# A change to a kernel

A Trainium2 kernel in raw Bass. Each change is traced through the code before it is run; then its result is given, and at the end why.

## The inputs

From the reference program:

~~~python
kernel_name = 'mk_adj_resnorm_d2_adj_128_bf9c23'
~~~

The reference program's inputs, by name, type and shape:

~~~text
x: float32 [8192, 128]
adj: float32 [8192, 8192]
L0_gnn_kernel: float32 [128, 128]
L0_gnn_bias: float32 [128]
L0_gnn_beta: float32 [8192]
L1_gnn_edge_index: int32 [2, 100]
L1_gnn_L: float32 [2, 2]
L1_gnn_mass: float32 [8192]
L1_gnn_evals0: float32 [64]
L1_gnn_evals1: float32 [128]
L1_gnn_diffusion_time: float32 [2, 128]
~~~

## The kernel

This version passes the check below.

~~~python
from contextlib import ExitStack
import concourse.bass as bass
from concourse import mybir
F32 = mybir.dt.float32
F32R = mybir.dt.float32r
ALU = mybir.AluOpType
ACT = mybir.ActivationFunctionType
AX = mybir.AxisListType
P = 128
N = 8192
F = 128
W = 512
TILES = N // P
BLOCKS = N // W
SUB = W // P
CHUNK = SUB * W
HALF = CHUNK // 2
RAW = 8
SPLIT = 4
LEAD = 3
HELD = 2
EPS = 1e-5
LATER = RAW - HELD - LEAD
BODY = [("A", c) for c in range(HELD)]
for i in range(BLOCKS - LEAD - HELD):
    BODY += [("A", HELD + i), ("T", LEAD + i)] if HELD + i < BLOCKS - LATER else [("T", LEAD + i)]
BODY += [("A", c) for c in range(BLOCKS - LEAD, BLOCKS - LATER)]
BODY += [("T", t) for t in range(BLOCKS - HELD, BLOCKS)]
BODY += [("A", BLOCKS - 3), ("T", 0), ("A", BLOCKS - 2), ("A", BLOCKS - 1)] + [("T", t) for t in range(1, LEAD)]
LAST_BODY = [("A", c) for c in range(HELD)]
for i in range(BLOCKS - LEAD - HELD):
    LAST_BODY += [None if i < LEAD else ("A", HELD + i - LEAD), ("T", LEAD + i)]
LAST_BODY += [("T", t) for t in range(BLOCKS - HELD, BLOCKS)]
LAST_BODY += [("A", c) for c in range(BLOCKS - (RAW - HELD), BLOCKS)]
assert BODY.index(("T", BLOCKS - HELD)) == LAST_BODY.index(("T", BLOCKS - HELD)) and len(LAST_BODY) == len(BODY)
L = len(BODY)
assert L == 2 * BLOCKS and BODY.index(("T", BLOCKS - HELD)) + RAW == L and L % RAW == 0
GAP_HEAD = RAW - HELD - LEAD
HEAD = BLOCKS + GAP_HEAD + LEAD
PASSES = BLOCKS - 2
LAST = HEAD + PASSES * L
TAIL = LAST + L
FINAL = TAIL + BLOCKS
ITEMS = [("T", t) for t in range(BLOCKS)] + [None] * GAP_HEAD + [("T", t) for t in range(LEAD)]
ITEMS += BODY * PASSES + LAST_BODY
ITEMS += [("A", c) for c in range(BLOCKS)] + [("Z", g) for g in range(BLOCKS * BLOCKS)]
def is_loaded(n):
    return ITEMS[n] is not None and not (ITEMS[n][0] == "A" and ITEMS[n][1] < HELD)
def is_turned(item):
    return item[0] == "T" and item[1] >= BLOCKS - HELD
LOADS = [sum(is_loaded(n) for n in range(at % RAW, at + 1, RAW)) for at in range(len(ITEMS))]
def running(marks):
    counts, count = [], 0
    for mark in marks:
        count += bool(mark)
        counts.append(count)
    return counts
STEPS = running(item is not None and item[0] == "T" and not is_turned(item) for item in ITEMS)
GPSIMD_LOW = {("A", c) for c in (1, 14, 15)}
BY_GPSIMD = [h == 1 and n < TAIL and ITEMS[n] in GPSIMD_LOW for n in range(len(ITEMS)) for h in range(2)]
LOW_GPSIMD = running(BY_GPSIMD)
LOW_VECTOR = running(ITEMS[u // 2] is not None and not BY_GPSIMD[u] for u in range(len(BY_GPSIMD)))
def missing_after(n):
    count = 0
    while n + 1 + count < len(ITEMS) and ITEMS[n + 1 + count] is None:
        count += 1
    return count
def build(nc, adj_t, adj_n, x_tiles, x_blocks, beta_mass, gnn_kernel, bias, evals0, evals1, times, x1_store, out):
    with ExitStack() as ctx:
        def sb(name, shape, dt=F32):
            return ctx.enter_context(nc.sbuf_tensor(name, shape, dt))
        def pb(name, shape):
            return ctx.enter_context(nc.psum_tensor(name, shape, F32))
        def sem(name):
            return ctx.enter_context(nc.semaphore(name))
        raw = sb("raw", [P, RAW, CHUNK])
        hi = sb("hi", [P, SPLIT, HALF], F32R)
        lo = sb("lo", [P, SPLIT, HALF], F32R)
        w_hi = sb("w_hi", [P, TILES * F], F32R)
        w_lo = sb("w_lo", [P, TILES * F], F32R)
        spec = sb("spec", [P, N])
        y_hi = sb("y_hi", [P, W], F32R)
        y_lo = sb("y_lo", [P, W], F32R)
        xi = sb("xi", [P, W])
        work = sb("work", [P, W])
        rows = sb("rows", [P, 2 * W])
        held_sums = sb("held_sums", [P, SUB, HELD])
        unused = sb("unused", [P, W], mybir.dt.bfloat16)
        k_sb = sb("k_sb", [P, F])
        bias_sb = sb("bias_sb", [P, F])
        ident = sb("ident", [P, P])
        ones = sb("ones", [P, 1])
        t_sb = sb("t_sb", [P, 2])
        bm = sb("bm", [P, 2 * SUB])
        e0 = xi[:, 0:TILES]
        e1 = xi[:, TILES:TILES + P]
        deg = sb("deg", [P, SUB])
        deg_held = sb("deg_held", [P, SUB])
        inv = sb("inv", [P, SUB])
        stats = sb("stats", [P, SUB, 6])
        mean = sb("mean", [P, SUB])
        gap = sb("gap", [P, SUB])
        var = sb("var", [P, SUB])
        root = sb("root", [P, SUB])
        quot = sb("quot", [P, SUB])
        rstd = sb("rstd", [P, SUB])
        shift = sb("shift", [P, SUB])
        res_t = spec[:, 0:2 * W].rearrange("p (b w) -> p b w", b=2)
        x1_in = spec[:, 2 * W:4 * W].rearrange("p (b w) -> p b w", b=2)
        fin = spec[:, 4 * W:6 * W].rearrange("p (b w) -> p b w", b=2)
        acc = pb("acc", [P, W])
        part = pb("part", [P, 2, W])
        turned = pb("turned", [P, 4, W])
        kout = pb("kout", [P, W])
        degp = turned[:, 3, 0:SUB]
        acc_end = [acc, kout]
        s_raw = [sem(f"s_raw{i}") for i in range(RAW)]
        s_hi = sem("s_hi")
        s_lo = sem("s_lo")
        s_lo_pool = sem("s_lo_pool")
        s_half = sem("s_half")
        s_rows = sem("s_rows")
        s_x = [sem(f"s_quarter{i}") for i in range(4)]
        s_whi = sem("s_whi")
        s_wlo = sem("s_wlo")
        s_zero = sem("s_zero")
        s_deg = sem("s_deg")
        s_share = sem("s_share")
        s_held = sem("s_held")
        s_xb = sem("s_xb")
        s_turn = sem("s_turn")
        s_evals = sem("s_evals")
        s_const = sem("s_const")
        s_ones = sem("s_ones")
        s_ident = sem("s_ident")
        s_negt = sem("s_negt")
        s_exp = sem("s_exp")
        s_xi = sem("s_xi")
        s_diag = sem("s_diag")
        s_agg = sem("s_agg")
        s_aggc = sem("s_aggc")
        s_kout = sem("s_kout")
        s_dve = sem("s_dve")
        s_var = sem("s_var")
        s_root = sem("s_root")
        s_y = sem("s_y")
        s_x1 = sem("s_x1")
        s_added = sem("s_added")
        s_norm = sem("s_norm")
        s_xn = sem("s_xn")
        s_yhi = sem("s_yhi")
        s_coef = sem("s_coef")
        s_zt = sem("s_zt")
        s_zhi = sem("s_zhi")
        s_zlo = sem("s_zlo")
        s_res = sem("s_res")
        s_rt = sem("s_rt")
        s_x1in = [sem("s_x1in0"), sem("s_x1in1")]
        s_sum = sem("s_sum")
        s_fin = sem("s_fin")
        s_out = sem("s_out")
        CONSTS = 3
        CHAIN = 11
        CHAIN_END = 8
        FEATURES_AT = BODY.index(("T", 0)) - 1
        CHAIN_AT = L - 4, L - 3, L - 2
        BIAS_AT = FEATURES_AT
        TURN_AT, SUM_AT, ROOT_AT, OUT_AT = 3, 6, 8, 11
        Z_TURN, Z_SPLIT = 11, 14
        out_blocks = out.rearrange("(b k p) f -> b p k f", k=SUB, p=P)
        block = ctx.enter_context(nc.Block())
        def landed(eng, q, m):
            per_pass = 0 if isinstance(m, int) else LOADS[q + L] - LOADS[q]
            eng.wait_ge(s_raw[q % RAW], m * (16 * per_pass) + 16 * LOADS[q])
        def halves(q, m, h):
            return m * (2 * L) + 2 * q + h + 1
        def turns(q, m, h):
            count = sum(item is not None and is_turned(item) for item in ITEMS[:q])
            return m * (2 * HELD) + 2 * count + h + 1
        def wait_low(eng, q, m, h):
            u = 2 * q + h
            done, counts = (s_lo_pool, LOW_GPSIMD) if BY_GPSIMD[u] else (s_lo, LOW_VECTOR)
            per_pass = 0 if isinstance(m, int) else counts[u + 2 * L] - counts[u]
            eng.wait_ge(done, m * per_pass + counts[u])
        def step_for(q, h):
            return 1 + (2 * missing_after(q) if h else 0)
        @block.sync
        def _(sp):
            def load(src, index, q, m):
                in_loop = not isinstance(m, int)
                before = (q + L if in_loop else q) - RAW
                while before >= 0 and ITEMS[before] is None:
                    before -= RAW
                if before >= 0:
                    u = 2 * before + 1
                    if ITEMS[before][0] == "T":
                        done, count, per_pass = s_rows, 2 * STEPS[before], 2 * (BLOCKS - HELD)
                    elif BY_GPSIMD[u]:
                        done, count, per_pass = s_lo_pool, LOW_GPSIMD[u], len(GPSIMD_LOW)
                    elif before < TAIL:
                        done, count, per_pass = s_lo, LOW_VECTOR[u], 2 * L - len(GPSIMD_LOW)
                    else:
                        done, count, per_pass = s_lo, LOW_VECTOR[u], 2 * L
                    sp.wait_ge(done, m * per_pass + count - per_pass if in_loop else count)
                sp.dma_start(raw[:, q % RAW, :], src[bass.ds(index, 1), :, :].rearrange("a p n -> p (a n)"))\
                  .then_inc(s_raw[q % RAW], 16)
            def load_step(t, block_at, q, m):
                if t < BLOCKS - HELD:
                    load(adj_t, block_at + t + HELD, q, m)
                else:
                    load(adj_n, block_at + t + HELD - BLOCKS, q, m)
            for n in range(HEAD):
                if n < 4:
                    quarter = slice(n * N // 4, (n + 1) * N // 4)
                    sp.dma_start(spec[:, quarter], x_tiles[:, quarter]).then_inc(s_x[n], 16)
                if ITEMS[n] is not None:
                    load_step(ITEMS[n][1], BLOCKS * (n >= BLOCKS), n, 0)
            def one_pass(order, q0, m, block_at):
                for q, item in enumerate(order):
                    if item is None:
                        continue
                    kind, t = item
                    if kind == "A":
                        if t >= HELD:
                            load(adj_n, block_at + t, q0 + q, m)
                    else:
                        load_step(t, block_at + (BLOCKS if t >= LEAD else 2 * BLOCKS), q0 + q, m)
            one_pass(BODY, HEAD, 0, 0)
            with sp.Fori(1, PASSES) as m:
                one_pass(BODY, HEAD, m, m * BLOCKS)
            one_pass(LAST_BODY, LAST, 0, PASSES * BLOCKS)
            for c in range(HELD, BLOCKS):
                load(adj_n, (BLOCKS - 1) * BLOCKS + c, TAIL + c, 0)
            def final(q0, m, first):
                for g in range(BLOCKS):
                    load(adj_t, m * (2 * BLOCKS) + first + g, q0 + g, m)
            final(FINAL, 0, 0)
            with sp.Fori(0, (BLOCKS - 2) // 2) as m:
                final(FINAL + BLOCKS, m, BLOCKS)
                final(FINAL + 2 * BLOCKS, m, 2 * BLOCKS)
            final(FINAL + (BLOCKS - 1) * BLOCKS, 0, (BLOCKS - 1) * BLOCKS)
            sp.wait_ge(s_out, 16 * BLOCKS)
            sp.wait_ge(s_x1, 16 * BLOCKS)
        @block.gpsimd
        def _(pool):
            nc.gpsimd.memset(ones[:, :], 1.0).then_inc(s_ones, 1)
            nc.gpsimd.memset(ident[:, :], 0.0).then_inc(s_ident, 1)
            pool.wait_ge(s_ident, 1)
            nc.gpsimd.affine_select(out=ident[:, :], in_=ident[:, :], compare_op=ALU.not_equal, fill=1.0,
                                    base=0, pattern=[[-1, P]], channel_multiplier=1).then_inc(s_ident, 1)
            def add_rows(t, q, m, s):
                landed(pool, q, m)
                before = m * (2 * (BLOCKS - HELD)) + 2 * (STEPS[q] - 1)
                head = isinstance(m, int) and m + s == 0
                first, second = raw[:, q % RAW, 0:HALF], raw[:, q % RAW, HALF:CHUNK]
                if t == 0:
                    if not head:
                        pool.wait_ge(s_deg, m + s)
                    wait_low(pool, q, m, 1)
                    nc.gpsimd.tensor_tensor(rows[:, :], first, second, ALU.add).then_inc(s_rows, 2)
                    return
                pool.wait_ge(s_rows, before)
                nc.gpsimd.tensor_tensor(rows[:, :], rows[:, :], first, ALU.add).then_inc(s_rows, 1)
                pool.wait_ge(s_rows, before + 1)
                wait_low(pool, q, m, 1)
                if head:
                    pool.wait_ge(s_share, t)
                    nc.gpsimd.tensor_tensor(rows[:, 0:W], rows[:, 0:W], second[:, 0:W], ALU.add).then_inc(s_rows, 1)
                else:
                    nc.gpsimd.tensor_tensor(rows[:, :], rows[:, :], second, ALU.add).then_inc(s_rows, 1)
            def low(q, m):
                pool.wait_ge(s_hi, halves(q, m, 1))
                wait_low(pool, q, m, 0)
                u = 2 * q + 1
                nc.gpsimd.tensor_tensor(lo[:, u % SPLIT, :], raw[:, q % RAW, HALF:CHUNK],
                                        hi[:, u % SPLIT, :].bitcast(F32), ALU.subtract).then_inc(s_lo_pool, 1)
            def add_bias(m, s):
                pool.wait_ge(s_agg, m + s + 1)
                nc.gpsimd.tensor_tensor(xi[:, :].rearrange("p (k f) -> p k f", f=F),
                                        xi[:, :].rearrange("p (k f) -> p k f", f=F),
                                        bias_sb[:, :].unsqueeze(1).to_broadcast([P, SUB, F]), ALU.add).then_inc(s_xb, 1)
            pool.wait_ge(s_const, 16 * CONSTS)
            for n in range(HEAD):
                if ITEMS[n] is not None and not is_turned(ITEMS[n]):
                    add_rows(ITEMS[n][1], n, 0, n // BLOCKS)
                if n == BLOCKS:
                    add_bias(0, 0)
            def one_pass(order, q0, m, s):
                for q, item in enumerate(order):
                    if item is not None and item[0] == "T" and not is_turned(item):
                        t = item[1]
                        add_rows(t, q0 + q, m, s + (0 if t >= LEAD else 1))
                    if item in GPSIMD_LOW:
                        low(q0 + q, m)
                    if q == BIAS_AT:
                        add_bias(m, s)
            with pool.Fori(0, PASSES) as m:
                one_pass(BODY, HEAD, m, 1)
            one_pass(LAST_BODY, LAST, 0, BLOCKS - 1)
            pool.wait_ge(s_exp, 2)
            pool.wait_ge(s_y, BLOCKS)
            for c in range(BLOCKS):
                if c:
                    pool.wait_ge(s_coef, 2 * c)
                nc.gpsimd.tensor_tensor(rows[:, 0:W].rearrange("p (k f) -> p k f", f=P),
                                        e1.unsqueeze(1).to_broadcast([P, SUB, P]),
                                        e0[:, c * SUB:(c + 1) * SUB].unsqueeze(2).to_broadcast([P, SUB, P]),
                                        ALU.mult).then_inc(s_coef, 1)
                pool.wait_ge(s_coef, 2 * c + 1)
                pool.wait_ge(s_added, (BLOCKS - 1) * BLOCKS + c + 2)
                nc.gpsimd.tensor_tensor(spec[:, c * W:(c + 1) * W], rows[:, 0:W], spec[:, c * W:(c + 1) * W],
                                        ALU.mult).then_inc(s_coef, 1)
        @block.scalar
        def _(act):
            act.dma_start(k_sb[:, :], gnn_kernel).then_inc(s_const, 16)
            act.dma_start(bias_sb[:, :], bias.partition_broadcast(P)).then_inc(s_const, 16)
            act.dma_start(t_sb[:, :], times).then_inc(s_const, 16)
            def split(q, m, item, between=None):
                turn = is_turned(item)
                if not turn:
                    landed(act, q, m)
                for h in range(2):
                    if not (isinstance(m, int) and 2 * q + h < SPLIT):
                        act.wait_ge(s_half, halves(q, m, h) - SPLIT)
                    if turn:
                        act.wait_ge(s_turn, turns(q, m, h))
                        src = turned[:, 2 * h:2 * h + 2, :].rearrange("p a w -> p (a w)")
                    else:
                        src = raw[:, q % RAW, h * HALF:(h + 1) * HALF]
                    nc.scalar.activation(hi[:, (2 * q + h) % SPLIT, :], src, ACT.Copy).then_inc(s_hi, step_for(q, h))
                    if h == 0 and between is not None:
                        between()
                    if sums:
                        held_row_sum(m, *sums.pop(0))
                if turn:
                    sums.extend((q, item[1] - BLOCKS + HELD, k) for k in range(SUB))
                    held_row_sum(m, *sums.pop(0))
            sums = []
            def held_row_sum(m, q, i, k):
                before = SUB * sum(item is not None and is_turned(item) for item in ITEMS[:q]) + k
                if before > 0:
                    act.wait_ge(s_held, m * (SUB * HELD) + before)
                nc.scalar.activation(unused[:, :], raw[:, q % RAW, k * W:(k + 1) * W], ACT.Copy,
                                     accum_out=held_sums[:, k, i:i + 1]).then_inc(s_held, 1)
            def load_block(m, s):
                if not (isinstance(m, int) and s + m == 0):
                    act.wait_ge(s_y, m + s)
                act.dma_start(xi[:, :], x_blocks[bass.ds(m + s, 1), :, :].rearrange("a p n -> p (a n)"))\
                   .then_inc(s_xi, 16)
                act.dma_start(bm[:, :], beta_mass[bass.ds(m + s, 1), :, :].rearrange("a p n -> p (a n)"))\
                   .then_inc(s_xi, 16)
            def diag(m, s):
                act.wait_ge(s_xi, m * 32 + 32 * (s + 1))
                if not (isinstance(m, int) and s + m == 0):
                    act.wait_ge(s_x1, m * 16 + 16 * s)
                for k in range(SUB):
                    nc.scalar.activation(work[:, k * P:(k + 1) * P], ident[:, :], ACT.Copy,
                                         scale=bm[:, k:k + 1]).then_inc(s_diag, 1)
            def copy_agg(m, s, bank):
                act.wait_ge(s_agg, m + s + 1)
                nc.scalar.activation(work[:, :], bank, ACT.Copy).then_inc(s_aggc, 1)
            def take_root(m, nth):
                act.wait_ge(s_var, m + nth + 1)
                nc.scalar.activation(root[:, :], var[:, :], ACT.Sqrt).then_inc(s_root, 1)
            def normalise(m, s):
                act.wait_ge(s_norm, m + s + 1)
                for k in range(SUB):
                    cols = slice(k * F, (k + 1) * F)
                    nc.scalar.activation(work[:, cols], work[:, cols], ACT.Identity, scale=rstd[:, k:k + 1],
                                         bias=shift[:, k:k + 1]).then_inc(s_xn, 1)
            def mass_high(m, s, last_a):
                act.wait_ge(s_xn, m * SUB + SUB * (s + 1))
                if last_a is not None:
                    act.wait_ge(s_half, last_a)
                for k in range(SUB):
                    cols = slice(k * F, (k + 1) * F)
                    nc.scalar.activation(y_hi[:, cols], work[:, cols], ACT.Copy, scale=bm[:, SUB + k:SUB + k + 1])\
                      .then_inc(s_yhi, 1)
            def store_x1(m, s):
                act.wait_ge(s_y, m + s + 1)
                act.dma_start(x1_store[bass.ds(m + s, 1), :, :].rearrange("a p n -> p (a n)"), work[:, :])\
                   .then_inc(s_x1, 16)
            load_block(0, 0)
            for n in range(HEAD):
                if n < 4:
                    quarter = slice(n * N // 4, (n + 1) * N // 4)
                    act.wait_ge(s_x[n], 16)
                    nc.scalar.activation(w_hi[:, quarter], spec[:, quarter], ACT.Copy).then_inc(s_whi, 1)
                if ITEMS[n] is not None:
                    split(n, 0, ITEMS[n])
                if 7 <= n < 7 + N // HALF:
                    if n == 7:
                        act.wait_ge(s_wlo, 4)
                    here = spec[:, (n - 7) * HALF:(n - 6) * HALF]
                    nc.scalar.activation(here, here, ACT.Copy, scale=0.0)\
                      .then_inc(s_zero if n < 6 + N // HALF else s_added, 1)
                if n == 4:
                    act.wait_ge(s_ident, 2)
                    diag(0, 0)
                if n == HEAD - 2:
                    copy_agg(0, 0, part[:, 0, :])
            while sums:
                held_row_sum(0, *sums.pop(0))
            take_root(0, 0)
            normalise(0, 0)
            mass_high(0, 0, None)
            def one_pass(order, q0, m, s):
                for q, item in enumerate(order):
                    between = None
                    if q == L - 1 and item == BODY[-1]:
                        between = lambda: mass_high(m, s + 1, halves(q0 + BODY.index(("A", BLOCKS - 1)), m, 1))
                    if item is not None:
                        split(q0 + q, m, item, between)
                    if q == 4:
                        store_x1(m, s)
                        load_block(m, s + 1)
                    if q == 10:
                        diag(m, s + 1)
                    if q == FEATURES_AT + 1:
                        copy_agg(m, s + 1, acc[:, :])
                    if q == L - 3:
                        take_root(m, s + 1)
                    if q == L - 2:
                        normalise(m, s + 1)
                if order is LAST_BODY:
                    mass_high(m, s + 1, halves(q0 + L - 1, m, 1))
                assert not sums
            with act.Fori(0, PASSES) as m:
                one_pass(BODY, HEAD, m, 0)
            one_pass(LAST_BODY, LAST, 0, PASSES)
            def split_z(c):
                act.wait_ge(s_zt, c + 1)
                nc.scalar.activation(w_hi[:, c * W:(c + 1) * W], turned[:, c % 4, :], ACT.Copy).then_inc(s_zhi, 1)
            for e in range(2 * BLOCKS):
                split(TAIL + e, 0, ITEMS[TAIL + e])
                if e == 0:
                    store_x1(0, BLOCKS - 1)
                    act.dma_start(e0, evals0.partition_broadcast(P)).then_inc(s_evals, 16)
                    act.dma_start(e1, evals1.partition_broadcast(P)).then_inc(s_evals, 16)
                if e == 1:
                    act.wait_ge(s_negt, 1)
                    act.wait_ge(s_evals, 32)
                    nc.scalar.activation(e0, e0, ACT.Exp, scale=t_sb[:, 0:1]).then_inc(s_exp, 1)
                    nc.scalar.activation(e1, e1, ACT.Exp, scale=t_sb[:, 1:2]).then_inc(s_exp, 1)
                if 0 <= e - Z_SPLIT < BLOCKS:
                    split_z(e - Z_SPLIT)
            def finish(g, m, j, b):
                if g == 0:
                    if j == 0:
                        act.wait_ge(s_zt, BLOCKS)
                        act.wait_ge(s_x1, 16 * BLOCKS)
                    act.dma_start(x1_in[:, b, :], x1_store[bass.ds(m * 2 + j, 1), :, :]
                                  .rearrange("a p n -> p (a n)")).then_inc(s_x1in[b], 16)
                if g == 1:
                    act.wait_ge(s_half, halves(FINAL + (j + 1) * BLOCKS - 1, m, 1))
                    nc.scalar.activation(res_t[:, b, :], acc_end[b][:, :], ACT.Copy).then_inc(s_res, 1)
                if g == ROOT_AT:
                    take_root(m * 2, BLOCKS + j)
                if g == OUT_AT:
                    act.wait_ge(s_fin, m * 2 + j + 1)
                    act.dma_start(out_blocks[bass.ds(m * 2 + j, 1), :, :, :].rearrange("a p k f -> (a p) k f"),
                                  fin[:, b, :].rearrange("p (k f) -> p k f", f=F)).then_inc(s_out, 16)
                if g == BLOCKS - 1:
                    act.wait_ge(s_out, m * 32 + 16 * (j + 1))
            def final(q0, m, j, b):
                for g in range(BLOCKS):
                    split(q0 + g, m, ("Z", g))
                    finish(g, m, j, b)
            with act.Fori(0, (BLOCKS - 2) // 2) as m:
                final(FINAL + BLOCKS, m, 0, 0)
                final(FINAL + 2 * BLOCKS, m, 1, 1)
            final(FINAL + (BLOCKS - 1) * BLOCKS, 0, BLOCKS - 2, 0)
            for g in range(BLOCKS):
                finish(g, 0, BLOCKS - 1, 1)
        @block.vector
        def _(dve):
            chain = [0]
            def link(ins, base):
                chain[0] += 1
                ins.then_inc(s_dve, 1)
                dve.wait_ge(s_dve, base + chain[0])
            def split(q, m, item, between=None):
                for h in range(2):
                    if h == 1 and between is not None:
                        between()
                    if BY_GPSIMD[2 * q + h]:
                        continue
                    dve.wait_ge(s_hi, halves(q, m, h))
                    if is_turned(item):
                        src = turned[:, 2 * h:2 * h + 2, :].rearrange("p a w -> p (a w)")
                    else:
                        src = raw[:, q % RAW, h * HALF:(h + 1) * HALF]
                    nc.vector.tensor_tensor(lo[:, (2 * q + h) % SPLIT, :], src,
                                            hi[:, (2 * q + h) % SPLIT, :].bitcast(F32), ALU.subtract)\
                      .then_inc(s_lo, 1)
            def add_part(m, s, c, q):
                dve.wait_ge(s_half, halves(q, m, 1))
                if True:
                    dve.wait_ge(s_added, m * BLOCKS + s * BLOCKS + c + 1)
                here = spec[:, (c % BLOCKS) * W:(c % BLOCKS + 1) * W]
                nc.vector.tensor_tensor(here, part[:, c % 2, :], here, ALU.add).then_inc(s_added, 1)
            def statistics(src, base):
                for k in range(SUB):
                    ins = nc.vector.bn_stats(stats[:, k, :], src[:, k * F:(k + 1) * F])
                link(ins, base)
                nc.vector.tensor_tensor(mean[:, :], stats[:, :, 1], stats[:, :, 4], ALU.add)
                nc.vector.tensor_tensor(gap[:, :], stats[:, :, 1], stats[:, :, 4], ALU.subtract)
                link(nc.vector.tensor_tensor(var[:, :], stats[:, :, 2], stats[:, :, 5], ALU.add), base)
                nc.vector.tensor_scalar(mean[:, :], mean[:, :], 0.5, None, ALU.mult)
                nc.vector.tensor_scalar(var[:, :], var[:, :], 1.0 / F, EPS, ALU.mult, ALU.add)
                link(nc.vector.scalar_tensor_tensor(out=quot[:, :], in0=gap[:, :], scalar=0.25, in1=gap[:, :],
                                                    op0=ALU.mult, op1=ALU.mult), base)
                nc.vector.tensor_tensor(var[:, :], var[:, :], quot[:, :], ALU.add).then_inc(s_var, 1)
            def reciprocal_root(m, nth, base):
                dve.wait_ge(s_root, m + nth + 1)
                link(nc.vector.reciprocal(rstd[:, :], root[:, :]), base)
                link(nc.vector.scalar_tensor_tensor(out=quot[:, :], in0=var[:, :], scalar=0.5, in1=rstd[:, :],
                                                    op0=ALU.mult, op1=ALU.mult), base)
                link(nc.vector.scalar_tensor_tensor(out=quot[:, :], in0=root[:, :], scalar=0.5, in1=quot[:, :],
                                                    op0=ALU.mult, op1=ALU.add), base)
                link(nc.vector.reciprocal(rstd[:, :], quot[:, :]), base)
            def centre(dst, src, k):
                return nc.vector.tensor_scalar(dst[:, k * F:(k + 1) * F], src[:, k * F:(k + 1) * F],
                                               mean[:, k:k + 1], rstd[:, k:k + 1], ALU.subtract, ALU.mult)
            def layer0(m, s):
                chain[0] = 0
                base = m * CHAIN + s * CHAIN
                dve.wait_ge(s_deg, m + s + 1)
                dve.wait_ge(s_xi, m * 32 + 32 * (s + 1))
                dve.wait_ge(s_held, m * (SUB * HELD) + SUB * HELD * (s + 1))
                nc.vector.tensor_reduce(deg_held[:, :], held_sums[:, :, :], AX.X, ALU.add)
                link(nc.vector.tensor_tensor(deg[:, :], degp, bm[:, 0:SUB], ALU.add), base)
                link(nc.vector.tensor_tensor(deg[:, :], deg[:, :], deg_held[:, :], ALU.add), base)
                link(nc.vector.reciprocal(inv[:, :], deg[:, :]), base)
            def layer0_sum(m, s):
                base = m * CHAIN + s * CHAIN
                dve.wait_ge(s_kout, m + s + 1)
                dve.wait_ge(s_xb, m + s + 1)
                for k in range(SUB):
                    cols = slice(k * F, (k + 1) * F)
                    ins = nc.vector.scalar_tensor_tensor(out=work[:, cols], in0=kout[:, cols], scalar=inv[:, k:k + 1],
                                                         in1=xi[:, cols], op0=ALU.mult, op1=ALU.add)
                link(ins, base)
                statistics(work, base)
            def layer0_normalise(m, s):
                base = m * CHAIN + s * CHAIN
                reciprocal_root(m, s, base)
                nc.vector.scalar_tensor_tensor(out=shift[:, :], in0=mean[:, :], scalar=-1.0, in1=rstd[:, :],
                                               op0=ALU.mult, op1=ALU.mult).then_inc(s_norm, 1)
            def layer0_mass(m, s):
                dve.wait_ge(s_yhi, m * SUB + SUB * (s + 1))
                for k in range(SUB):
                    cols = slice(k * F, (k + 1) * F)
                    ins = nc.vector.scalar_tensor_tensor(out=y_lo[:, cols], in0=work[:, cols],
                                                         scalar=bm[:, SUB + k:SUB + k + 1],
                                                         in1=y_hi[:, cols].bitcast(F32),
                                                         op0=ALU.mult, op1=ALU.subtract)
                ins.then_inc(s_y, 1)
                assert chain[0] == CHAIN
            LAYER0 = [layer0, layer0_sum, layer0_normalise, layer0_mass]
            dve.wait_ge(s_const, 16 * CONSTS)
            nc.vector.tensor_scalar(t_sb[:, :], t_sb[:, :], -1.0, None, ALU.mult).then_inc(s_negt, 1)
            for n in range(HEAD):
                if n < 4:
                    quarter = slice(n * N // 4, (n + 1) * N // 4)
                    dve.wait_ge(s_whi, n + 1)
                    nc.vector.tensor_tensor(w_lo[:, quarter], spec[:, quarter], w_hi[:, quarter].bitcast(F32),
                                            ALU.subtract).then_inc(s_wlo, 1)
                if ITEMS[n] is not None:
                    split(n, 0, ITEMS[n])
                if 1 <= n < BLOCKS - HELD:
                    tile = raw[:, n % RAW, (SUB - 1) * W:SUB * W]
                    if n == 1:
                        nc.vector.tensor_copy(kout[:, :], tile).then_inc(s_share, 1)
                    else:
                        dve.wait_ge(s_share, n - 1)
                        nc.vector.tensor_tensor(kout[:, :], kout[:, :], tile, ALU.add).then_inc(s_share, 1)
                if n == BLOCKS - 1:
                    dve.wait_ge(s_rows, 2 * (BLOCKS - HELD))
                    dve.wait_ge(s_share, BLOCKS - HELD - 1)
                    nc.vector.tensor_tensor(rows[:, W:2 * W], rows[:, W:2 * W], kout[:, :], ALU.add)\
                      .then_inc(s_share, 1)
            for part_of in LAYER0:
                part_of(0, 0)
            dve.wait_ge(s_zero, N // HALF - 1)
            def one_pass(order, q0, m, s):
                for q, item in enumerate(order):
                    if q in CHAIN_AT:
                        LAYER0[CHAIN_AT.index(q)](m, s + 1)
                    between = None
                    if q == L - 1 and item == BODY[-1]:
                        between = lambda: layer0_mass(m, s + 1)
                    last = order[q - 2] if q >= 2 else None
                    add = last is not None and last[0] == "A"
                    if add and item is not None and item[0] == "A":
                        between = lambda: add_part(m, s, last[1], q0 + q - 2)
                    if item is not None:
                        split(q0 + q, m, item, between)
                    if add and not (item is not None and item[0] == "A"):
                        add_part(m, s, last[1], q0 + q - 2)
                for q in range(len(order) - 2, len(order)):
                    if order[q][0] == "A":
                        add_part(m, s, order[q][1], q0 + q)
                if order is LAST_BODY:
                    layer0_mass(m, s + 1)
            with dve.Fori(0, PASSES) as m:
                one_pass(BODY, HEAD, m, 0)
            one_pass(LAST_BODY, LAST, 0, PASSES)
            for e in range(2 * BLOCKS):
                if 0 <= e - 2 < BLOCKS:
                    split(TAIL + e, 0, ITEMS[TAIL + e], lambda: add_part(0, BLOCKS - 1, e - 2, TAIL + e - 2))
                else:
                    split(TAIL + e, 0, ITEMS[TAIL + e])
                if 0 <= e - Z_SPLIT < BLOCKS:
                    c = e - Z_SPLIT
                    dve.wait_ge(s_zhi, c + 1)
                    nc.vector.tensor_tensor(w_lo[:, c * W:(c + 1) * W], turned[:, c % 4, :],
                                            w_hi[:, c * W:(c + 1) * W].bitcast(F32), ALU.subtract).then_inc(s_zlo, 1)
            def finish(g, m, j, b):
                base = BLOCKS * CHAIN + m * (2 * CHAIN_END) + j * CHAIN_END
                if g == SUM_AT:
                    chain[0] = 0
                    dve.wait_ge(s_rt, m * 2 + j + 1)
                    dve.wait_ge(s_x1in[b], m * 16 + 16 * (j // 2 + 1))
                    link(nc.vector.tensor_tensor(x1_in[:, b, :], turned[:, 2 + b, :], x1_in[:, b, :], ALU.add), base)
                    statistics(x1_in[:, b, :], base)
                if g == ROOT_AT:
                    reciprocal_root(m * 2, BLOCKS + j, base)
                    for k in range(SUB):
                        ins = centre(fin[:, b, :], x1_in[:, b, :], k)
                    ins.then_inc(s_fin, 1)
                    assert chain[0] == CHAIN_END
            def final(q0, m, j, b):
                for g in range(BLOCKS):
                    split(q0 + g, m, ("Z", g))
                    finish(g, m, j, b)
            with dve.Fori(0, (BLOCKS - 2) // 2) as m:
                final(FINAL + BLOCKS, m, 0, 0)
                final(FINAL + 2 * BLOCKS, m, 1, 1)
            final(FINAL + (BLOCKS - 1) * BLOCKS, 0, BLOCKS - 2, 0)
            for g in range(BLOCKS):
                finish(g, 0, BLOCKS - 1, 1)
        @block.tensor
        def _(pe):
            def multiply(dst, left_hi, left_lo, first_tile, q, m, start, stop, ahead=None, between=None):
                for h in range(2):
                    at = (2 * q + h) % SPLIT
                    pe.wait_ge(s_hi, halves(q, m, h))
                    for k in range(2):
                        cols = slice((first_tile + 2 * h + k) * P, (first_tile + 2 * h + k + 1) * P)
                        moving = hi[:, at, k * W:(k + 1) * W]
                        nc.tensor.matmul(dst, left_hi[:, cols], moving, start=(start and h == 0 and k == 0), stop=False)
                        nc.tensor.matmul(dst, left_lo[:, cols], moving, start=False, stop=False)
                    wait_low(pe, q, m, h)
                    for k in range(2):
                        cols = slice((first_tile + 2 * h + k) * P, (first_tile + 2 * h + k + 1) * P)
                        ins = nc.tensor.matmul(dst, left_hi[:, cols], lo[:, at, k * W:(k + 1) * W],
                                               start=False, stop=(stop and h == 1 and k == 1))
                    ins.then_inc(s_half, step_for(q, h))
                    if ahead is not None and is_turned(ahead):
                        turn_half(ahead, q + 2, m, h)
                    if between is not None and h == 0:
                        between()
            def turn_half(item, q, m, h):
                landed(pe, q, m)
                if item[1] > BLOCKS - HELD:
                    wait_low(pe, q - 1, m, h)
                for k in range(2):
                    for b in range(SUB):
                        at = b * W + (2 * h + k) * P
                        turn = nc.tensor.transpose(turned[:, 2 * h + k, b * P:(b + 1) * P],
                                                   raw[:, q % RAW, at:at + P], ident[:, :])
                turn.then_inc(s_turn, 1)
            def first_product(t, q, m, s, bank, ahead=None):
                if t == 0 and not (isinstance(m, int) and m + s < 2):
                    pe.wait_ge(s_aggc, m + s)
                multiply(bank, w_hi, w_lo, SUB * ((t + HELD) % BLOCKS), q, m, t == 0, False, ahead)
                if t == BLOCKS - 1:
                    pe.wait_ge(s_diag, m * SUB + SUB * (s + 1))
                    for k in range(SUB):
                        cols = slice(k * P, (k + 1) * P)
                        ins = nc.tensor.matmul(bank[:, cols], xi[:, cols], work[:, cols],
                                               start=False, stop=(k == SUB - 1))
                    ins.then_inc(s_agg, 1)
                    degree_product(m, s)
            def degree_product(m, s):
                pe.wait_ge(s_rows, m * (2 * (BLOCKS - HELD)) + 2 * (BLOCKS - HELD) * (s + 1))
                if isinstance(m, int) and m + s == 0:
                    pe.wait_ge(s_share, BLOCKS - HELD)
                for k in range(SUB):
                    for a in range(2):
                        ins = nc.tensor.matmul(turned[:, 3, k:k + 1], rows[:, a * W + k * P:a * W + (k + 1) * P],
                                               ones[:, :], start=(a == 0), stop=(a == 1))
                ins.then_inc(s_deg, 1)
            def feature_product(m, s):
                pe.wait_ge(s_aggc, m + s + 1)
                for k in range(SUB):
                    cols = slice(k * P, (k + 1) * P)
                    ins = nc.tensor.matmul(kout[:, k * F:(k + 1) * F], work[:, cols], k_sb[:, :], start=True, stop=True)
                ins.then_inc(s_kout, 1)
            def second_product(c, q, m, s, ahead=None, between=None):
                if c == 0:
                    pe.wait_ge(s_y, m + s + 1)
                if c >= 1:
                    pe.wait_ge(s_added, m * BLOCKS + s * BLOCKS + c)
                multiply(part[:, c % 2, :], y_hi, y_lo, 0, q, m, True, True, ahead, between)
            pe.wait_ge(s_const, 16 * CONSTS)
            pe.wait_ge(s_ones, 1)
            pe.wait_ge(s_ident, 2)
            for n in range(HEAD):
                if ITEMS[n] is None:
                    continue
                t = ITEMS[n][1]
                if n < BLOCKS:
                    pe.wait_ge(s_wlo, max(u + HELD for u in range(n + 1) if u < BLOCKS - HELD) // 4 + 1)
                    first_product(t, n, 0, 0, part[:, 0, :], ITEMS[n + 2] if n + 2 < BLOCKS else None)
                else:
                    first_product(t, n, 0, 1, acc[:, :])
                    if t == 0:
                        feature_product(0, 0)
            def one_pass(order, q0, m, s):
                for q, item in enumerate(order):
                    kind, t = item or (None, None)
                    ahead = order[q + 2] if q + 2 < len(order) else None
                    if item is None:
                        pass
                    elif kind == "A":
                        between = (lambda: feature_product(m, s + 1)) if q == FEATURES_AT else None
                        second_product(t, q0 + q, m, s, ahead, between)
                    elif t >= LEAD:
                        first_product(t, q0 + q, m, s + 1, acc[:, :], ahead)
                    else:
                        first_product(t, q0 + q, m, s + 2, acc[:, :], ahead)
            with pe.Fori(0, PASSES) as m:
                one_pass(BODY, HEAD, m, 0)
            one_pass(LAST_BODY, LAST, 0, PASSES)
            for e in range(2 * BLOCKS):
                if e < BLOCKS:
                    second_product(e, TAIL + e, 0, BLOCKS - 1)
                else:
                    pe.wait_ge(s_zlo, e - BLOCKS + 1)
                    multiply(acc[:, :], w_hi, w_lo, SUB * (e - BLOCKS), TAIL + e, 0,
                             e == BLOCKS, e == 2 * BLOCKS - 1)
                c = e - Z_TURN
                if 0 <= c < BLOCKS:
                    pe.wait_ge(s_coef, 2 * (c + 1))
                    if c >= 4:
                        pe.wait_ge(s_zlo, c - 3)
                    for k in range(SUB):
                        at = c * W + k * P
                        turn = nc.tensor.transpose(turned[:, c % 4, k * P:(k + 1) * P], spec[:, at:at + P], ident[:, :])
                    turn.then_inc(s_zt, 1)
            def finish(g, m, j, b):
                if g == TURN_AT:
                    pe.wait_ge(s_res, m * 2 + j + 1)
                    for k in range(SUB):
                        cols = slice(k * P, (k + 1) * P)
                        turn = nc.tensor.transpose(turned[:, 2 + b, cols], res_t[:, b, cols], ident[:, :])
                    turn.then_inc(s_rt, 1)
            def final(q0, m, j, b):
                for g in range(BLOCKS):
                    multiply(acc_end[1 - b][:, :], w_hi, w_lo, SUB * g, q0 + g, m, g == 0, g == BLOCKS - 1)
                    finish(g, m, j, b)
            with pe.Fori(0, (BLOCKS - 2) // 2) as m:
                final(FINAL + BLOCKS, m, 0, 0)
                final(FINAL + 2 * BLOCKS, m, 1, 1)
            final(FINAL + (BLOCKS - 1) * BLOCKS, 0, BLOCKS - 2, 0)
            finish(TURN_AT, 0, BLOCKS - 1, 1)
def kernel(**inputs):
    import numpy as np
    import concourse.bacc as bacc
    from concourse.bass_utils import run_bass_kernel_spmd
    adj = np.asarray(inputs["adj"])
    x = np.asarray(inputs["x"])
    beta_mass = np.stack([np.asarray(inputs["L0_gnn_beta"]), np.asarray(inputs["L1_gnn_mass"])])
    arrays = {
        "adj_t": adj.reshape(BLOCKS, W, BLOCKS, SUB, P).transpose(0, 2, 4, 3, 1).reshape(-1, P, CHUNK),
        "adj_n": adj.reshape(BLOCKS, SUB, P, BLOCKS, W).transpose(0, 3, 2, 1, 4).reshape(-1, P, CHUNK),
        "x_tiles": x.reshape(TILES, P, F).transpose(1, 0, 2).reshape(P, TILES * F),
        "x_blocks": x.reshape(BLOCKS, SUB, P, F).transpose(0, 2, 1, 3).reshape(BLOCKS, P, SUB * F),
        "beta_mass": beta_mass.reshape(2, BLOCKS, SUB, P).transpose(1, 3, 0, 2).reshape(BLOCKS, P, 2 * SUB),
        "gnn_kernel": np.asarray(inputs["L0_gnn_kernel"]),
        "bias": np.asarray(inputs["L0_gnn_bias"]),
        "evals0": np.asarray(inputs["L1_gnn_evals0"]),
        "evals1": np.asarray(inputs["L1_gnn_evals1"]),
        "times": np.asarray(inputs["L1_gnn_diffusion_time"]).T,
    }
    arrays = {name: np.ascontiguousarray(a) for name, a in arrays.items()}
    nc = bacc.Bacc("TRN2", target_bir_lowering=False, num_devices=1)
    args = [nc.dram_tensor(name, a.shape, F32, kind="ExternalInput").ap() for name, a in arrays.items()]
    args.append(nc.dram_tensor("x1_store", (BLOCKS, P, SUB * F), F32).ap())
    args.append(nc.dram_tensor("out", (N, F), F32, kind="ExternalOutput").ap())
    build(nc, *args)
    result = run_bass_kernel_spmd(nc, [arrays], core_ids=[0])
    return result.results[0]["out"]
~~~

## The check

Each version is built for the chip and then run in the instruction-level simulator with its race detector on. The run must end, and the outputs must be finite and agree with the reference within bounds. A version can fail by a data race, a semaphore race, a deadlock, NaN or inf, wrong values, a read of memory that it has not written, or a refusal by the build. The simulator fills memory that was never written with NaN and refuses most reads of bytes that still belong to an earlier tile. The race detector takes semaphore waits and drains, with what follows from them, as order. Queue order serves between TensorE's matmuls and transposes, except in the row-tile case below; on another engine it does not order a compute instruction's write after an earlier compute instruction's read, whatever the distance. It also counts as data races, when nothing orders them, two engines on one PSUM bank and 32-partition quadrant, reads included; two matmuls from different row tiles of one tiling mode into one bank and quadrant; and two Pool instructions in which different Q7 cores both read or both write the same 16 partitions, the cores being counted from each operand's start partition. A wait on an engine's compute instruction covers its earlier compute instructions. Most reads of SBUF or PSUM bytes last written under another tensor's name are refused, padding included.

## Change 1, to the kernel above

~~~diff
--- before.py
+++ after.py
@@ -28,8 +28,9 @@
 BODY += [("T", t) for t in range(BLOCKS - HELD, BLOCKS)]
 BODY += [("A", BLOCKS - 3), ("T", 0), ("A", BLOCKS - 2), ("A", BLOCKS - 1)] + [("T", t) for t in range(1, LEAD)]
 LAST_BODY = [("A", c) for c in range(HELD)]
+LEFT_OUT = 8,9,10
 for i in range(BLOCKS - LEAD - HELD):
-    LAST_BODY += [None if i < LEAD else ("A", HELD + i - LEAD), ("T", LEAD + i)]
+    LAST_BODY += [None if i in LEFT_OUT else ("A", len(LAST_BODY) - i - sum(at < i for at in LEFT_OUT)), ("T", LEAD + i)]
 LAST_BODY += [("T", t) for t in range(BLOCKS - HELD, BLOCKS)]
 LAST_BODY += [("A", c) for c in range(BLOCKS - (RAW - HELD), BLOCKS)]
 assert BODY.index(("T", BLOCKS - HELD)) == LAST_BODY.index(("T", BLOCKS - HELD)) and len(LAST_BODY) == len(BODY)
~~~

### Trace

1. The diff has two hunks of one purpose.
   - `LEFT_OUT = 8,9,10` is a new tuple of loop indices.
   - The `LAST_BODY` loop line now puts `None` where `i in LEFT_OUT` and numbers the "A" items by `len(LAST_BODY) - i - sum(...)`. It alters the item order of the last pass only, and so `ITEMS`, `LOADS`, the low counts, `missing_after`, the raw slots loaded, and what each engine's `one_pass(LAST_BODY, ...)` issues. No buffer shape changes.

2. List by hand. BLOCKS=16, L=32, HEAD=22, LAST=22+14*32=470, TAIL=502. The right side is evaluated before the append, so at `i` the length is 2+2i. i=0 gives A2, i=7 gives 16-7=A9. i=8,9,10 give None at q=18, 20, 22. T3..T13 stay at q=3,5,..,23. T14, T15 are at q=24, 25, and A10..A15 at q=26..31. Every A and T occurs once. Both indices of T14 are 24 and both lengths are 32, so the asserts hold.

3. Do the s_hi and s_half counts survive the new gaps? `step_for` adds 2 per missing item at h=1. T10 (q=17), T11 (19) and T12 (21) each step 3 at h=1. For q=19, h=0, the Scalar wait is `halves - SPLIT`, locally 39-4=35, which is exactly what q=17, h=0 gives. Slots 2 and 3 of hi are then reused after their reader. This closes.

4. Do the loads stay matched? For q=26 the previous slot user is sought at 18, which is None, so `before -= RAW` reaches 10, holding A6. It waits on its `s_lo` count. q=28 goes to 12 and q=30 to 14 in the same way. T14's slot is (470+24)%8=6, equal to TAIL%8=6, so the held block for A0 is still in place. This closes.

5. Does Vector's `add_part` handle the gaps? At q=18 `last` is A9 and the item is None, so the second branch adds it. At q=20, 22 and 24 the `last` is T10 (q=18 is skipped as item, and order[18] is None for q=20), None for q=22 and None for q=24. The statement about q=20 needs correcting: its `last` is order[18], thus None, and the guard `last is not None` covers it. All adds happen once.

6. Early part of the pass: A2 at q=2 behaves as in BODY. It waits `s_added` for c=2, met by the initial increment and A0's add, which Vector issues between the halves of q=2. No cycle there.

7. Who transposes T14? The transposes are issued only from `multiply`: `if ahead is not None and is_turned(ahead): turn_half(ahead, q + 2, m, h)`. In PE's `one_pass`, `ahead = order[q + 2]`, but `if item is None: pass` issues no product. T14 at q=24 is ahead of q=22. In BODY q=22 is A12, and in the old LAST_BODY it was A9. Now it is None, so `turn_half` for T14 is never called, for either half. No other call of `turn_half` exists.

8. Values: turned items before LAST+24 are 2 from the head and 14*2 from the passes, 30 in all, giving s_turn=60. Scalar's `split` of T14 runs `act.wait_ge(s_turn, turns(q, m, h))` with 2*30+0+1=61. The next possible increment is T15's, issued by PE inside T13's product at q=23. That one first runs `if item[1] > BLOCKS - HELD: wait_low(pe, q - 1, m, h)`, with 15 > 14, so it waits for the low half of T14 (q=24, h=0).

9. That low half is Vector's, after `dve.wait_ge(s_hi, halves(q, m, h))` for q=24. s_hi for q=24 comes from Scalar's activation, which sits behind s_turn>=61. So PE waits for Vector, Vector for Scalar, and Scalar for PE. s_turn remains 60 with no other incrementer.

10. Remaining places: `FEATURES_AT`=26 holds A10 and `CHAIN_AT`=28..30 are unchanged, all beyond the stop. GPSIMD low items A1, A14, A15 stay at q=1, 30, 31. Gpsimd row sums up to T13 need only Vector's lows and landed loads.

11. Weighing: counters, slots and adds before q=23 of the last pass appear ordered, so no race or bad read is met first. The cycle at T13/T14 is certain on every schedule. The forecast is a hang in the last pass.

Verdict before the run: it deadlocks (chance of passing: 2 in 100).

### Result

The version deadlocked.

~~~text
DeadlockException: Deadlock detected!
simulate(): machine quiescent with 43 timeline(s) still parked — deadlock:
  core 0 I-1343: parked on SemWait { wait: SyncWait { sync_type: semaphore, id: 133, ant_name: Some("s_agg"), wait_mode: sem_ge_imm, wait_value: Some(16), wait_reg: None }, receive_overhead_ns: 35 }
  core 0 I-2104: parked on SemWait { wait: SyncWait { sync_type: semaphore, id: 124, ant_name: Some("s_turn"), wait_mode: sem_ge_imm, wait_value: Some(61), wait_reg: None }, receive_overhead_ns: 8 }
  core 0 I-3523: parked on SemWait { wait: SyncWait { sync_type: semaphore, id: 108, ant_name: Some("s_hi"), wait_mode: sem_ge_imm, wait_value: Some(989), wait_reg: None }, receive_overhead_ns: 7 }
[cut]
~~~

## Trying a fix

Steps 7 to 9 found this fault: the message's I-2104, parked on `s_turn` for 61, is step 8's wait for T14. The repair must issue T14's two `turn_half` calls at the empty q=22; doing so in PE's `None` branch keeps the chosen gaps 8, 9, 10.

~~~diff
--- before.py
+++ after.py
@@ -725,5 +725,7 @@
                     ahead = order[q + 2] if q + 2 < len(order) else None
                     if item is None:
-                        pass
+                        if ahead is not None and is_turned(ahead):
+                            for h in range(2):
+                                turn_half(ahead, q0 + q + 2, m, h)
                     elif kind == "A":
                         between = (lambda: feature_product(m, s + 1)) if q == FEATURES_AT else None
~~~

PE now raises `s_turn` to 61 and 62 before T13's product, so Scalar and Vector can finish T14 before T15's turn needs its low half. T14's load waits only for A9's low half at q=16, and the `turned` banks were released in the previous pass, by T15's product and by the `degp` read ahead of `s_y`. No count changes. The remaining risk is a fault beyond q=24 that the hang hid, though A10 to A15 keep their former places. Chance of passing: 90 in 100.

The patched version passed the check.

The pass confirms that T14's missing turn was the fault on this path; the patched version was not run on a chip. The patch cures it and keeps gaps 8, 9, 10, but T14's two halves no longer interleave with a product's halves. In the forecast, "waits only for A9's low half" is too narrow: Sync issues that load behind T13's, which waits on `s_rows` for T9. The "must" before the patch is too strict as well: by the code, T14's turns could also be issued inside T13's product, ahead of T15's turn (not run).

## Why change 1 failed

The deciding rule comes from the code: PE must issue a turned block's transposes before it waits for anything that depends on them, and in the failing version only the product of a real item two positions earlier did so. Before the change position 22 held A9 in `LAST_BODY` and A12 in `BODY`, so T14 was turned. The missing increment would hang a chip as well (not run). The debugging page of the Trainium skill names unsatisfiable semaphore waits as a usual cause of hangs.

The trace in hindsight. The forecast was right, by the real cause. Step 7 decided it, and steps 8 and 9 gave the value 61 and the cycle; 60 and position 24 recount correctly.

Step 1 is false in "The diff has two hunks": it has one hunk with two edits. Step 5 first gives T10 as the `last` at q=20, which is false: `order[18]` is `None`, as the same step then corrects. Step 2's "Every A and T occurs once" is too wide: A0 to A15 and T3 to T15 do, while T0 to T2 of the last block come in the pass before. None of these touches the finding.

The failing run settles that Scalar stops at 61; PE's wait on T14's low part is not in the printed message. The patched version ran past the stop with the same item order and passed, which bears out steps 3 to 5 on the counts, loads and adds around the gaps.

To carry over. When a schedule gets empty positions, list every action that is issued from a neighbouring item (here the transpose two positions ahead) and check that no emptied position was its only issuer.
